# A change to a kernel

A Trainium2 kernel in raw Bass. Each change is traced through the code before it is run; then its result is given, and at the end why.

## The inputs

The reference program's inputs, by name, type and shape:

~~~text
x: float32 [16, 128, 256]
ctx_2048: float32 [16, 128, 256]
mask_BxS2_bk0: bool [16, 128]
L0_xattn_wq: float32 [256, 256]
L0_xattn_bq: float32 [256]
L0_xattn_wkv: float32 [512, 256]
L0_xattn_bkv: float32 [512]
L0_xattn_wp: float32 [256, 256]
L0_xattn_bp: float32 [256]
L0_ffn_attn_norm_w: float32 [256]
L0_ffn_q_w: float32 [2048, 256]
L0_ffn_k_w: float32 [512, 256]
L0_ffn_v_w: float32 [512, 256]
L0_ffn_o_w: float32 [256, 2048]
L0_ffn_q_norm_w: float32 [128]
L0_ffn_k_norm_w: float32 [128]
L0_ffn_ffn_norm_w: float32 [256]
L0_ffn_gate_w: float32 [8, 256]
L0_ffn_wg: float32 [8, 176, 256]
L0_ffn_wu: float32 [8, 176, 256]
L0_ffn_wd: float32 [8, 256, 176]
L1_ffn_w_gate: float32 [1024, 256]
L1_ffn_w_up: float32 [1024, 256]
L1_ffn_w_down: float32 [256, 1024]
L1_ffn_subln_weight: float32 [1024]
L2_xattn_q_w: float32 [256, 256]
L2_xattn_q_b: float32 [256]
L2_xattn_k_w: float32 [256, 256]
L2_xattn_k_b: float32 [256]
L2_xattn_v_w: float32 [256, 256]
L2_xattn_v_b: float32 [256]
L2_xattn_k_img_w: float32 [256, 256]
L2_xattn_k_img_b: float32 [256]
L2_xattn_v_img_w: float32 [256, 256]
L2_xattn_v_img_b: float32 [256]
L2_xattn_o_w: float32 [256, 256]
L2_xattn_o_b: float32 [256]
L2_xattn_norm_q_w: float32 [256]
L2_xattn_norm_k_w: float32 [256]
L2_xattn_norm_k_img_w: float32 [256]
L2_ffn_A: float32 [64, 16, 256]
L2_ffn_B: float32 [64, 256, 16]
L2_ffn_W: float32 [256, 256]
L2_ffn_bias: float32 [256]
L3_xattn_Wq: float32 [256, 256]
L3_xattn_bq: float32 [256]
L3_xattn_Wkv: float32 [256, 512]
L3_xattn_bkv: float32 [512]
L3_xattn_Wp: float32 [256, 256]
L3_xattn_bp: float32 [256]
L3_ffn_gate_w: float32 [8, 256]
L3_ffn_expert_gate: float32 [8, 176, 256]
L3_ffn_expert_up: float32 [8, 176, 256]
L3_ffn_expert_down: float32 [8, 256, 176]
L3_ffn_shared_gate: float32 [352, 256]
L3_ffn_shared_up: float32 [352, 256]
L3_ffn_shared_down: float32 [256, 352]
~~~

## The kernel

This version passes the check below. Parts that the changes do not touch are left out, as marked.

~~~python
from contextlib import ExitStack
import concourse.bass as bass
from concourse import mybir
F32 = mybir.dt.float32
BF16 = mybir.dt.bfloat16
U8 = mybir.dt.uint8
ALU = mybir.AluOpType
ACT = mybir.ActivationFunctionType
X = mybir.AxisListType.X
RMAX = bass.bass_isa.ReduceOp.max
RADD = bass.bass_isa.ReduceOp.add
P = 128
B = 16
D = 256
DC = D // P
NH, HD = 16, 16
GH, GKV, GD = 16, 4, 128
E, I, ISH = 8, 176, 352
# ... lines 19 to 21 left out
PAIR = 2
NI = B // PAIR
MAGIC = 12582912.0
NEG = -1.0e30
W_XATT0 = dict(wq=DC * D, wp=DC * D, wk=DC * 2 * D, wv=DC * D, bq=4, bk=4, bv=D, bp=D)
W_GQA = dict(wq=DC * GH * GD, wk=DC * GKV * GD, wv=DC * GKV * GD, wo=GH * D, norm=D,
             qn=GD, kn=GD, cos=GD // 2, sin=GD // 2)
W_MOE0 = dict(gate=DC * E, wg=DC * EI, wu=DC * EI, wd=EI // P * D, norm=D)
W_BIT = dict(wg=DC * F, wu=DC * F, wd=F // P * D, g=F)
W_XATT2 = dict(wq=DC * D, wk=DC * D, wv=DC * D, wo=DC * D, bq=D, bk=D, bv=D, bo=D, nq=D, nk=D)
W_ARROW = dict(a=DC * AR * RR, b=AR * RR // P * D, w=DC * D, bias=D)
W_QKV3 = dict(wq=DC * D, wk=DC * D, wv=DC * D, bq=D, bk=D, bv=D)
GU3 = EI + ISH
DN3 = -(-GU3 // P)
W_MOE3 = dict(wp=DC * D, bp=D, gate=DC * E, wg=DC * GU3, wu=DC * GU3, wd=DN3 * D)
def words(layout):
    return sum(layout.values())
# ... lines 39 to 42 left out
def semaphores(nc, ctx, phase, names):
    return {k: ctx.enter_context(nc.semaphore(phase + k)) for k in names.split()}
def end_phase(nc, sems):
    numbers = sorted(s.num for s in sems.values())
# ... lines 47 to 49 left out
def tiles(eng, t):
    n = [t * PAIR + (j + 1) for j in range(PAIR)]
    return n if isinstance(t, int) else [eng.snap(x) for x in n]
def overlapped(eng, body):
    body(0, None)
# ... lines 55 to 60 stand in the diff
def credit(nc, k, sems, **first):
    for c, (name, count) in enumerate(first.items()):
        nc.vector.memset(k["scratch"][:, 8 + c:9 + c], 0.0).then_inc(sems[name], count)
def xatt0(nc, k, x_in, x_out, ctx_T, arena, load_next):
    with ExitStack() as ctx:
        def sb(name, shape, dt=F32):
            return ctx.enter_context(nc.sbuf_tensor("xatt0_" + name, shape, dt))
        def w(name):
            return part(arena, W_XATT0, name)
# ... lines 70 to 86 stand in the diff
        mv = sb("mv", [P, PAIR, 2])
# ... lines 88 to 93 stand in the diff
        v = sb("v", [P, PAIR, NH, HD + 1])
        mx = sb("mx", [P, PAIR, 4, 4])
        pr = sb("pr", [P, PAIR, 4, 4, P])
        pT = sb("pT", [P, PAIR, 4, 4, P])
        rd = sb("rd", [P, PAIR, NH])
        o = sb("o", [P, PAIR, D])
        oT = sb("oT", [P, PAIR, DC, P])
        y = sb("y", [P, PAIR, D])
# ... lines 102 to 150 stand in the diff
            dve.wait_ge(s["wmax"], 2)
            nc.vector.tensor_scalar(wsm[:, :, 1], wsm[:, :, 0], 1.0 / 127.0, 1e-8, ALU.mult, ALU.max).then_inc(s["wscale"], 1)
            dve.wait_ge(s["wscale"], 1)
            nc.vector.reciprocal(wsm[:, :, 2], wsm[:, :, 1]).then_inc(s["wrecip"], 1)
            dve.wait_ge(s["wrecip"], 1)
            for c in range(2 * DC):
                src = w("wq" if c < DC else "wp").rearrange("p (c d) -> p c d", c=DC)[:, c % DC]
                nc.vector.tensor_scalar(wi[:, c], src, wsm[:, c, 2:3], MAGIC, ALU.mult, ALU.add).then_inc(s["wround"], 1)
# ... lines 159 to 165 stand in the diff
                    nc.vector.tensor_copy(wqT[:, ic, 8 * oc:8 * oc + 8, 0:HD],
                                          TP[:, 0, oc * DC + ic].rearrange("p (h d) -> p h d", d=HD))
                    last = nc.vector.tensor_copy(wpT[:, ic, oc * P:(oc + 1) * P], TP[:, 1, oc * DC + ic])
            last.then_inc(s["wt_done"], 1)
            def norm(j, n, turn):
                dve.wait_ge(s[f"x_loaded{j}"], turn * 16)
                nc.vector.bn_stats(st[:, j], xt[:, j]).then_inc(s["stats"], 1)
                hold(dve, k["scratch"][:, j:j + 1], s["stats"], n[j])
                nc.vector.bn_aggr(mv[:, j], st[:, j]).then_inc(s["mean"], 1)
                dve.wait_ge(s["mean"], n[j])
                nc.vector.tensor_scalar(sm[:, j, 0:1], mv[:, j, 1:2], 1e-5, None, ALU.add).then_inc(s["var"], 1)
            def quantise(j, n, turn):
                dve.wait_ge(s["rstd"], n[j])
                nc.vector.tensor_scalar(xn[:, j], xt[:, j], mv[:, j, 0:1], sm[:, j, 1:2], ALU.subtract, ALU.mult).then_inc(s["normed"], 1)
                dve.wait_ge(s["normed"], n[j])
                nc.vector.tensor_reduce(sm[:, j, 2:3], xn[:, j], X, ALU.max, apply_absolute_value=True).then_inc(s["amax"], 1)
                dve.wait_ge(s["amax"], n[j])
                nc.vector.tensor_scalar(sm[:, j, 3:4], sm[:, j, 2:3], 1.0 / 127.0, 1e-8, ALU.mult, ALU.max).then_inc(s["scale"], 1)
                dve.wait_ge(s["scale"], n[j])
                nc.vector.reciprocal(sm[:, j, 4:5], sm[:, j, 3:4]).then_inc(s["recip"], 1)
                dve.wait_ge(s["recip"], n[j])
                nc.vector.tensor_scalar(xn[:, j], xn[:, j], sm[:, j, 4:5], MAGIC, ALU.mult, ALU.add).then_inc(s["rounded"], 1)
                dve.wait_ge(s["rounded"], n[j])
                nc.vector.tensor_scalar(xn[:, j], xn[:, j], MAGIC, sm[:, j, 3:4], ALU.subtract, ALU.mult).then_inc(s["quantised"], 1)
            def keys(j, n, turn):
                dve.wait_ge(s["kT_psum"], n[j])
                nc.vector.tensor_tensor(kT[:, j], M[:, j].rearrange("p (c m) -> p c m", c=4),
# ... lines 193 to 203 stand in the diff
                nc.vector.tensor_reduce(mx[:, j], S, X, ALU.max).then_inc(s["row_max"], 1)
                dve.wait_ge(s["row_max"], n[j])
                for g in range(4):
                    last = nc.vector.tensor_tensor(pr[:, j, g], S[:, g], mx[:, j, g].unsqueeze(2).to_broadcast([P, 4, P]), ALU.subtract)
                last.then_inc(s["shifted"], 1)
            def output(j, n, turn):
                O = M[:, j, 0:NH * (HD + 1)].rearrange("p (h d) -> p h d", h=NH)
                dve.wait_ge(s["o_psum"], n[j])
                nc.vector.reciprocal(rd[:, j], O[:, :, HD]).then_inc(s["denom"], 1)
                dve.wait_ge(s["denom"], n[j])
                nc.vector.tensor_tensor(o[:, j].rearrange("p (h d) -> p h d", h=NH), O[:, :, 0:HD],
                                        rd[:, j].unsqueeze(2).to_broadcast([P, NH, HD]), ALU.mult).then_inc(s["o_norm"], 1)
# ... lines 216 to 219 left out
                dve.wait_ge(s["o_scale"], n[j])
                nc.vector.reciprocal(sm[:, j, 7:8], sm[:, j, 6:7]).then_inc(s["o_recip"], 1)
                dve.wait_ge(s["o_recip"], n[j])
                nc.vector.tensor_scalar(o[:, j], o[:, j], sm[:, j, 7:8], MAGIC, ALU.mult, ALU.add).then_inc(s["o_rounded"], 1)
                dve.wait_ge(s["o_rounded"], n[j])
# ... lines 225 to 238 stand in the diff
            for m in range(2):
                for oc in range(DC):
# ... lines 241 to 247 stand in the diff
                for c in range(4):
                    for ic in range(DC):
                        last = nc.tensor.matmul(M[:, j, c * P:(c + 1) * P], wk[:, ic, c * P:(c + 1) * P], ct[:, j, ic],
                                                start=ic == 0, stop=ic == DC - 1)
# ... lines 252 to 272 stand in the diff
            def scores(j, n, turn):
                pe.wait_ge(s["qT"], n[j])
                pe.wait_ge(s["shifted"], n[j])
                for c in range(4):
                    for g in range(4):
                        r = slice(32 * g, 32 * g + 32)
                        last = nc.tensor.matmul(S[:, g, c], qT[r, j, c], kT[r, j, c], start=True, stop=True)
                last.then_inc(s["s_psum"], 1)
            def turn_p(j, n, turn):
                pe.wait_ge(s["exped"], n[j])
                for g in range(4):
                    if g < 2:
                        pe.wait_ge(s["pT"], n[j] * 4 - 3)
                    else:
                        pe.wait_ge(s["pT"], n[j] * 4 + (g - 4))
                    for c in range(4):
                        last = nc.tensor.transpose(TP[:, g % 2, c], pr[:, j, g, c], k["ident"][:])
                    last.then_inc(s["pT_psum"], 1)
            def attend(j, n, turn):
                O = M[:, j, 0:NH * (HD + 1)].rearrange("p (h d) -> p h d", h=NH)
                pe.wait_ge(s["pT"], n[j] * 4 + 1)
                for c in range(4):
                    for g in range(4):
                        last = nc.tensor.matmul(O[:, 4 * c + g], pT[:, j, g, c], v[:, j, 4 * c + g], start=True, stop=True)
                last.then_inc(s["o_psum"], 1)
            def turn_o(j, n, turn):
                pe.wait_ge(s["o_quantised"], n[j])
                for ic in range(DC):
                    last = nc.tensor.transpose(M[:, j, ic * P:(ic + 1) * P], o[:, j, ic * P:(ic + 1) * P], k["ident"][:])
                last.then_inc(s["oT_psum"], 1)
            def project(j, n, turn):
                pe.wait_ge(s["oT"], n[j])
# ... lines 305 to 318 stand in the diff
    GROUPS = HQK // 4 + GH // 4
    SEQ = PAIR * GROUPS
    with ExitStack() as ctx:
        def sb(name, shape, dt=F32):
            return ctx.enter_context(nc.sbuf_tensor("gqa_" + name, shape, dt))
        def w(name):
            return part(arena, W_GQA, name)
        s = semaphores(nc, ctx, "gqa_", """
            mask_made tables weights_next x_loaded0 x_loaded1 stored0 stored1
            stats mean var rstd ms1 ms ms_eps rms normed scaled hT_psum hT k_psum k_copied v_psum v_copied
            q_psum q_copied squared summed q_eps q_rms rope_a rope_b roped qk_scaled
            turned evacuated s_psum row_max shifted exped row_sum row_recip p_norm oT_psum oT y_psum kept y""")
        BIG = k["psum"][:, 0:4, :]
        TP = k["psum"][:, 4:6, :].rearrange("p r (c m) -> p r c m", c=4)
        M = k["psum"][:, 6:8, :]
        rot = sb("rot", [P, 4, GD])
        cmask = sb("cmask", [P, 4, P], BF16)
        one = sb("one", [P, 1])
        xt = sb("xt", [P, PAIR, D])
        st = sb("st", [P, PAIR, 6])
        mv = sb("mv", [P, PAIR, 2])
        sm = sb("sm", [P, PAIR, 8])
        xn = sb("xn", [P, PAIR, D])
        xr = sb("xr", [P, PAIR, D])
# ... lines 343 to 349 left out
        pr = sb("pr", [P, PAIR, GH, P])
        pT = sb("pT", [P, PAIR, GH, P])
# ... lines 352 to 356 left out
        def _(sp):
            def body(front, back):
                if front is not None:
                    for j in range(PAIR):
                        sp.wait_ge(s["normed"], front * PAIR + 1)
                        sp.dma_start(xt[:, j], x_in[front * PAIR + j]).then_inc(s[f"x_loaded{j}"], 16)
                if back is not None:
                    m = tiles(sp, back)
                    for j in range(PAIR):
                        sp.wait_ge(s["y"], m[j] + 1)
                        sp.dma_start(hid_out[back * PAIR + j], y[:, j]).then_inc(s[f"stored{j}"], 16)
            overlapped(sp, body)
            for j in range(PAIR):
                sp.wait_ge(s[f"stored{j}"], (NI + 1) * 16)
            load_next(sp, s["weights_next"])
        @block.gpsimd
        def _(pool):
            nc.gpsimd.memset(one[:], 1.0)
# ... lines 375 to 378 left out
            def body(front, back):
                if front is not None:
                    n = tiles(pool, front)
                    for j in range(PAIR):
                        pool.wait_ge(s["var"], n[j])
                        nc.gpsimd.tensor_tensor(sm[:, j, 1:2], sm[:, j, 0:1], k["neg_half"][:], ALU.pow).then_inc(s["rstd"], 1)
                    for j in range(PAIR):
                        pool.wait_ge(s["ms_eps"], n[j])
                        nc.gpsimd.tensor_tensor(sm[:, j, 5:6], sm[:, j, 4:5], k["neg_half"][:], ALU.pow).then_inc(s["rms"], 1)
                    for j in range(PAIR):
                        pool.wait_ge(s["q_eps"], n[j])
                        nc.gpsimd.tensor_tensor(nq[:, j, 1], nq[:, j, 0], k["neg_half"][:].to_broadcast([P, HQK]), ALU.pow).then_inc(s["q_rms"], 1)
                        pool.wait_ge(s["roped"], n[j] + 1)
                        pool.wait_ge(s["q_rms"], n[j])
                        nc.gpsimd.tensor_tensor(ra[:, j], ra[:, j], nq[:, j, 1].unsqueeze(2).to_broadcast([P, HQK, GD]), ALU.mult).then_inc(s["qk_scaled"], 1)
                    for j in range(PAIR):
                        if back is not None:
                            pool.wait_ge(s["y"], n[j] - 1)
                        pool.wait_ge(s["normed"], n[j] + 1)
                        nc.gpsimd.tensor_tensor(xr[:, j], xn[:, j], one[:].to_broadcast([P, D]), ALU.mult).then_inc(s["kept"], 1)
            overlapped(pool, body)
        @block.scalar
        def _(act):
            def turned_h(j, n, t):
                act.wait_ge(s["hT_psum"], n[j])
                nc.scalar.copy(hT[:, j], M[:, j, 0:DC * P]).then_inc(s["hT"], 1)
            def keys(j, n, t):
                act.wait_ge(s["k_psum"], n[j])
                act.wait_ge(s["roped"], n[0])
                nc.scalar.copy(qs[:, j, GH:HQK], M[:, j]).then_inc(s["k_copied"], 1)
            def values(j, n, t, m):
# ... lines 410 to 413 left out
            def queries(j, n, t):
# ... lines 415 to 426 left out
            def exp(j, n, t):
                act.wait_ge(s["shifted"], n[j])
                nc.scalar.activation(pr[:, j], pr[:, j], ACT.Exp, scale=GD ** -0.5).then_inc(s["exped"], 1)
            def turned_p(j, n, t):
                evacuate(pT, j, t, GH // 4, PAIR * (HQK // 4) + j * (GH // 4))
# ... lines 432 to 434 left out
            def body(front, back):
                n = tiles(act, front) if front is not None else None
                m = tiles(act, back) if back is not None else None
                if back is not None:
                    turned_qk(0, m, back)
                if front is not None:
                    for stage in (turned_h, keys):
                        for j in range(PAIR):
                            stage(j, n, front)
                if back is not None:
                    turned_qk(1, m, back)
                    for j in range(PAIR):
                        exp(j, m, back)
                if front is not None:
                    queries(0, n, front)
                if back is not None:
                    for stage in (turned_p, attended):
                        for j in range(PAIR):
                            stage(j, m, back)
                if front is not None:
                    for j in range(PAIR):
                        values(j, n, front, m)
                    queries(1, n, front)
            overlapped(act, body)
        @block.vector
        def _(dve):
            credit(nc, k, s, y=1, oT=1, normed=1, roped=1, kept=2, evacuated=2, stored0=16, stored1=16)
            half = GD // 2
# ... lines 463 to 471 left out
            def norm(j, n, turn):
# ... lines 473 to 477 left out
                nc.vector.tensor_scalar(sm[:, j, 0:1], mv[:, j, 1:2], 1e-5, None, ALU.add).then_inc(s["var"], 1)
# ... lines 479 to 481 left out
                nc.vector.tensor_scalar(xn[:, j], xt[:, j], mv[:, j, 0:1], sm[:, j, 1:2], ALU.subtract, ALU.mult).then_inc(s["normed"], 1)
# ... lines 483 to 487 left out
            def scale(j, n, turn):
                dve.wait_ge(s["rms"], n[j])
                dve.wait_ge(s["normed"], n[j] + 1)
                nc.vector.scalar_tensor_tensor(h[:, j], xn[:, j], sm[:, j, 5:6], w("norm"), ALU.mult, ALU.mult).then_inc(s["scaled"], 1)
# ... lines 492 to 504 left out
            def softmax(j, n, turn):
# ... lines 506 to 519 left out
            def residual(j, n, turn):
# ... lines 521 to 524 left out
            def body(front, back):
                if front is not None:
                    n, turn = tiles(dve, front), front + 1
                    for stage in (norm, rms, scale):
                        for j in range(PAIR):
                            stage(j, n, turn)
                if back is not None:
                    m, before = tiles(dve, back), back + 1
                    for stage in (softmax, sums):
                        for j in range(PAIR):
                            stage(j, m, before)
                if front is not None:
                    for j in range(PAIR):
                        rope(j, n, turn)
                if back is not None:
                    for j in range(PAIR):
                        residual(j, m, before)
            overlapped(dve, body)
        @block.tensor
        def _(pe):
            pe.wait_ge(s["mask_made"], 2)
            wk, wv, wq = (w(m).rearrange("p (c o) -> p c o", c=DC) for m in ("wk", "wv", "wq"))
# ... lines 547 to 552 left out
            def keys(j, n, t):
# ... lines 554 to 557 left out
            def values(j, n, t):
# ... lines 559 to 562 left out
            def queries(j, n, t, m):
# ... lines 564 to 583 left out
            def scores(j, n, t):
# ... lines 585 to 595 left out
            def turn_p(j, n, t):
                pe.wait_ge(s["p_norm"], n[j])
                turn(pr, j, t, GH // 4, PAIR * (HQK // 4) + j * (GH // 4))
            def attend(j, n, t, front):
# ... lines 600 to 609 left out
            def project(j, n, t):
# ... lines 611 to 614 left out
            def body(front, back):
                n = tiles(pe, front) if front is not None else None
                m = tiles(pe, back) if back is not None else None
                def run(stages, count, t):
                    if t is not None:
                        for stage in stages:
                            for j in range(PAIR):
                                stage(j, count, t)
                if back is not None:
                    turn_qk(0, m, back)
                    scores(0, m, back)
                    if front is not None:
                        pe.wait_ge(s["y"], m[0])
                run((turn_h, keys), n, front)
                if back is not None:
                    turn_qk(1, m, back)
                    scores(1, m, back)
                run((values,), n, front)
                if front is not None:
                    queries(0, n, front, m)
                run((turn_p,), m, back)
                if back is not None:
                    for j in range(PAIR):
                        attend(j, m, back, n)
                if front is not None:
                    queries(1, n, front, m)
                if back is not None:
                    for j in range(PAIR):
                        pe.wait_ge(s["v_copied"], (n or m)[j])
                        project(j, m, back)
            overlapped(pe, body)
    end_phase(nc, s)
def moe(nc, k, layout, x_in, src_in, out, arena, load_next):
# ... lines 648 to 654 left out
    with ExitStack() as ctx:
        def sb(name, shape, dt=F32):
            return ctx.enter_context(nc.sbuf_tensor(("moe0_" if first else "moe3_") + name, shape, dt))
        def w(name):
            return part(arena, layout, name)
# ... lines 660 to 665 left out
        TP = k["psum"][:, 4:6, :].rearrange("p r (c m) -> p r c m", c=4)
        M = k["psum"][:, 6:8, :]
        index = sb("index", [P, 2, E])
        xt = sb("xt", [P, PAIR, D])
# ... lines 670 to 672 left out
        sm = sb("sm", [P, PAIR, 12])
# ... lines 674 to 704 left out
                        nc.gpsimd.tensor_tensor(xt[:, j], xt[:, j], w("bp"), ALU.add).then_inc(s["biased"], 1)
                for j in range(PAIR):
                    pool.wait_ge(s["var"], n[j])
                    nc.gpsimd.tensor_tensor(sm[:, j, 1:2], sm[:, j, 0:1], k["neg_half"][:], ALU.pow).then_inc(s["rstd"], 1)
# ... lines 709 to 714 left out
        def _(act):
            with act.Fori(0, NI) as i:
# ... lines 717 to 723 left out
                def exp(j):
                    act.wait_ge(s["shifted"], n[j])
                    nc.scalar.activation(rt[:, j, 1], rt[:, j, 0], ACT.Exp).then_inc(s["exped"], 1)
# ... lines 727 to 750 left out
        def _(dve):
# ... lines 752 to 757 left out
            def project(j, n, turn):
# ... lines 759 to 761 left out
            def stats(j, n, turn):
# ... lines 763 to 773 left out
                    nc.vector.tensor_scalar(sm[:, j, 0:1], sm[:, j, 2:3], 1e-6, None, ALU.add).then_inc(s["var"], 1)
                else:
                    nc.vector.tensor_scalar(sm[:, j, 0:1], mv[:, j, 1:2], 1e-5, None, ALU.add).then_inc(s["var"], 1)
            def norm(j, n, turn):
                dve.wait_ge(s["rstd"], n[j])
                if first:
                    nc.vector.scalar_tensor_tensor(tok[:, j], ht[:, j], sm[:, j, 1:2], w("norm"), ALU.mult, ALU.mult).then_inc(s["tok"], 1)
# ... lines 781 to 787 left out
                nc.vector.tensor_scalar(rt[:, j, 0], L, sm[:, j, 3:4], None, ALU.subtract).then_inc(s["shifted"], 1)
# ... lines 789 to 824 left out
            def residual(j, n, turn):
# ... lines 826 to 840 left out
        def _(pe):
# ... lines 842 to 844 left out
            with pe.Fori(0, NI) as i:
# ... lines 846 to 851 left out
                def project(j):
# ... lines 853 to 895 left out
def xmask(nc, k, x_in, x_out, ctx_T, ctx_rows, masks, load_next):
    with ExitStack() as ctx:
        def sb(name, shape, dt=F32):
            return ctx.enter_context(nc.sbuf_tensor("xmask_" + name, shape, dt))
# ... lines 900 to 903 left out
        M = k["psum"][:, 6:8, :]
        xt = sb("xt", [P, PAIR, D])
        ct = sb("ct", [P, PAIR, DC, P])
# ... lines 907 to 912 left out
        sm = sb("sm", [P, PAIR, 8])
        xn = sb("xn", [P, PAIR, D])
        xT = sb("xT", [P, PAIR, DC, P])
        pr = sb("pr", [P, PAIR, P])
        pT = sb("pT", [P, PAIR, P])
# ... lines 918 to 933 left out
                    nc.gpsimd.tensor_tensor(sm[:, j, 1:2], sm[:, j, 0:1], k["neg_half"][:], ALU.pow).then_inc(s["rstd"], 1)
        @block.scalar
        def _(act):
            with act.Fori(0, NI) as i:
# ... lines 938 to 941 left out
                def turned_x(j):
                    act.wait_ge(s["xT_psum"], n[j])
                    nc.scalar.copy(xT[:, j], M[:, j, 0:DC * P]).then_inc(s["xT"], 1)
                def exp(j):
                    act.wait_ge(s["bias"], n[j])
                    nc.scalar.activation(pr[:, j], pr[:, j], ACT.Exp, bias=sm[:, j, 3:4], scale=D ** -0.5,
                                         accum_out=sm[:, j, 4:5]).then_inc(s["exped"], 1)
                def turned_p(j):
                    act.wait_ge(s["pT_psum"], n[j])
                    nc.scalar.copy(pT[:, j], M[:, j, P:2 * P]).then_inc(s["pT"], 1)
# ... lines 952 to 960 left out
        def _(dve):
            credit(nc, k, s, y=1, stored0=16, stored1=16)
            def norm(j, n, turn):
# ... lines 964 to 968 left out
                nc.vector.tensor_scalar(sm[:, j, 0:1], mv[:, j, 1:2], 1e-5, None, ALU.add).then_inc(s["var"], 1)
# ... lines 970 to 975 left out
                nc.vector.tensor_scalar(xn[:, j], xt[:, j], mv[:, j, 0:1], sm[:, j, 1:2], ALU.subtract, ALU.mult).then_inc(s["normed"], 1)
            def softmax(j, n, turn):
                dve.wait_ge(s["s_psum"], n[j])
                nc.vector.tensor_tensor(pr[:, j], M[:, j, 0:P], mf[:, j], ALU.mult).then_inc(s["kept"], 1)
# ... lines 980 to 992 left out
            def residual(j, n, turn):
# ... lines 994 to 1003 left out
        def _(pe):
            with pe.Fori(0, NI) as i:
                n, turn = tiles(pe, i), pe.snap(i + 1)
                def turn_x(j):
# ... lines 1008 to 1011 left out
                def scores(j):
# ... lines 1013 to 1017 left out
                def turn_p(j):
                    pe.wait_ge(s["exped"], n[j])
                    nc.tensor.transpose(M[:, j, P:2 * P], pr[:, j], k["ident"][:]).then_inc(s["pT_psum"], 1)
                def attend(j):
# ... lines 1022 to 1029 left out
def bit(nc, k, x_in, x_out, arena, load_next):
# ... lines 1031 to 1034 left out
    with ExitStack() as ctx:
        def sb(name, shape, dt=F32):
            return ctx.enter_context(nc.sbuf_tensor("bit_" + name, shape, dt))
        def w(name):
            return part(arena, W_BIT, name)
# ... lines 1040 to 1046 left out
        M = k["psum"][:, 6:8, :]
        MB = M.rearrange("p j c -> p (j c)").bitcast(BF16).rearrange("p (j c) -> p j c", j=PAIR)
        TP = k["psum"][:, 4:6, :].rearrange("p j c -> p (j c)").bitcast(BF16).rearrange("p (j c m) -> p j c m", j=PAIR, m=P)
# ... lines 1050 to 1052 left out
        xt = sb("xt", [P, PAIR, D])
        st = sb("st", [P, PAIR, 6])
        mv = sb("mv", [P, PAIR, 2])
        sm = sb("sm", [P, PAIR, 24])
        xn = sb("xn", [P, PAIR, D])
        xq = sb("xq", [P, PAIR, D], BF16)
        xT = sb("xT", [P, PAIR, DC, P], BF16)
# ... lines 1060 to 1081 left out
                    nc.gpsimd.tensor_tensor(sm[:, j, 1:2], sm[:, j, 0:1], k["neg_half"][:], ALU.pow).then_inc(s["rstd"], 1)
# ... lines 1083 to 1087 left out
                    nc.gpsimd.tensor_tensor(sm[:, j, 12:13], sm[:, j, 11:12], k["neg_half"][:], ALU.pow).then_inc(s["rstd2"], 1)
        @block.scalar
        def _(act):
            with act.Fori(0, NI) as i:
                n = tiles(act, i)
                def turned_x(j):
                    act.wait_ge(s["xT_psum"], n[j])
                    nc.scalar.copy(xT[:, j], MB[:, j, 0:DC * P]).then_inc(s["xT"], 1)
# ... lines 1096 to 1118 left out
        def _(dve):
# ... lines 1120 to 1139 left out
            def norm(j, n, turn):
# ... lines 1141 to 1145 left out
                nc.vector.tensor_scalar(sm[:, j, 0:1], mv[:, j, 1:2], 1e-5, None, ALU.add).then_inc(s["var"], 1)
            def quantise(j, n, turn):
                dve.wait_ge(s["rstd"], n[j])
                nc.vector.tensor_scalar(xn[:, j], xt[:, j], mv[:, j, 0:1], sm[:, j, 1:2], ALU.subtract, ALU.mult).then_inc(s["normed"], 1)
                dve.wait_ge(s["normed"], n[j])
                nc.vector.tensor_reduce(sm[:, j, 2:3], xn[:, j], X, ALU.max, apply_absolute_value=True).then_inc(s["amax"], 1)
# ... lines 1152 to 1156 left out
                nc.vector.tensor_scalar(xn[:, j], xn[:, j], sm[:, j, 4:5], MAGIC, ALU.mult, ALU.add).then_inc(s["rounded"], 1)
                dve.wait_ge(s["rounded"], n[j])
                nc.vector.tensor_scalar(xq[:, j], xn[:, j], MAGIC, None, ALU.subtract).then_inc(s["quantised"], 1)
# ... lines 1160 to 1197 left out
            def residual(j, n, turn):
# ... lines 1199 to 1213 left out
        def _(pe):
# ... lines 1215 to 1217 left out
            with pe.Fori(0, NI) as i:
                n = tiles(pe, i)
                def turn_x(j):
# ... lines 1221 to 1248 left out
def xatt2(nc, k, x_in, x_out, ctx_T, arena, load_next):
    GROUPS = 2 + 4
    SEQ = PAIR * GROUPS
    with ExitStack() as ctx:
        def sb(name, shape, dt=F32):
            return ctx.enter_context(nc.sbuf_tensor("xatt2_" + name, shape, dt))
        def w(name):
            return part(arena, W_XATT2, name)
# ... lines 1257 to 1260 left out
        S = k["psum"][:, 0:4, :].rearrange("p g (c m) -> p g c m", c=4)
        TP = k["psum"][:, 4:6, :].rearrange("p r (c m) -> p r c m", c=4)
        M = k["psum"][:, 6:8, :]
        bqk = arena[:, 4 * DC * D:4 * DC * D + 2 * D]
        nqk = arena[:, 4 * DC * D + 4 * D:4 * DC * D + 6 * D]
        xt = sb("xt", [P, PAIR, D])
        ct = sb("ct", [P, PAIR, DC, P])
        st = sb("st", [P, PAIR, 6])
        mv = sb("mv", [P, PAIR, 2])
        sm = sb("sm", [P, PAIR, 8])
        xn = sb("xn", [P, PAIR, D])
        xb = sb("xb", [P, PAIR, D])
        xT = sb("xT", [P, PAIR, DC, P])
# ... lines 1274 to 1279 left out
        pr = sb("pr", [P, PAIR, 4, 4, P])
        pT = sb("pT", [P, PAIR, 4, 4, P])
        rd = sb("rd", [P, PAIR, NH])
        o = sb("o", [P, PAIR, D])
        oT = sb("oT", [P, PAIR, DC, P])
# ... lines 1285 to 1302 left out
                    nc.gpsimd.tensor_tensor(sm[:, j, 1:2], sm[:, j, 0:1], k["neg_half"][:], ALU.pow).then_inc(s["rstd"], 1)
# ... lines 1304 to 1308 left out
                    nc.gpsimd.tensor_tensor(sm[:, j, 6:8], sm[:, j, 4:6], k["neg_half"][:].to_broadcast([P, 2]), ALU.pow).then_inc(s["rms"], 1)
        @block.scalar
        def _(act):
            with act.Fori(0, NI) as i:
                n = tiles(act, i)
                def turned_x(j):
                    act.wait_ge(s["xT_psum"], n[j])
                    nc.scalar.copy(xT[:, j], M[:, j, 0:DC * P]).then_inc(s["xT"], 1)
# ... lines 1317 to 1325 left out
                def exp(j):
                    act.wait_ge(s["shifted"], n[j] + 1)
                    nc.scalar.activation(pr[:, j], pr[:, j], ACT.Exp, scale=HD ** -0.5).then_inc(s["exped"], 1)
                def turned_p(j):
                    for g in range(4):
                        evacuate(pT[:, j, g], 2 * PAIR + 4 * j + g)
                def turned_o(j):
                    act.wait_ge(s["oT_psum"], n[j])
                    nc.scalar.copy(oT[:, j], M[:, j, 0:DC * P]).then_inc(s["oT"], 1)
# ... lines 1335 to 1343 left out
        def _(dve):
            credit(nc, k, s, y=1, shifted=1, evacuated=2, stored0=16, stored1=16)
            dve.wait_ge(s["padded"], 1)
            def norm(j, n, turn):
# ... lines 1348 to 1352 left out
                nc.vector.tensor_scalar(sm[:, j, 0:1], mv[:, j, 1:2], 1e-5, None, ALU.add).then_inc(s["var"], 1)
            def scaled(j, n, turn):
                dve.wait_ge(s["rstd"], n[j])
                nc.vector.tensor_scalar(xn[:, j], xt[:, j], mv[:, j, 0:1], sm[:, j, 1:2], ALU.subtract, ALU.mult).then_inc(s["normed"], 1)
# ... lines 1357 to 1359 left out
            def values(j, n, turn):
# ... lines 1361 to 1376 left out
            def softmax(j, n, turn):
# ... lines 1378 to 1383 left out
            def output(j, n, turn):
# ... lines 1385 to 1390 left out
            def residual(j, n, turn):
# ... lines 1392 to 1401 left out
        def _(pe):
            wq, wk, wv, wo = (w(m).rearrange("p (c o) -> p c o", c=DC) for m in ("wq", "wk", "wv", "wo"))
            with pe.Fori(0, NI) as i:
                n, loop = tiles(pe, i), pe.snap(i + 1)
                def turn_x(j):
# ... lines 1407 to 1417 left out
                def values(j):
# ... lines 1419 to 1431 left out
                def scores(j):
# ... lines 1433 to 1439 left out
                def turn_p(j):
# ... lines 1441 to 1443 left out
                def attend(j):
# ... lines 1445 to 1451 left out
                def turn_o(j):
# ... lines 1453 to 1456 left out
                def project(j):
# ... lines 1458 to 1466 left out
def arrow(nc, k, x_in, x_out, arena, load_next):
# ... lines 1468 to 1470 left out
    with ExitStack() as ctx:
        def sb(name, shape, dt=F32):
            return ctx.enter_context(nc.sbuf_tensor("arrow_" + name, shape, dt))
        def w(name):
            return part(arena, W_ARROW, name)
# ... lines 1476 to 1479 left out
        V = k["psum"][:, 0:4, :].rearrange("p (j b) c -> p j (b c)", j=PAIR)
        TP = k["psum"][:, 4:6, :].rearrange("p r (c m) -> p r c m", c=4)
        M = k["psum"][:, 6:8, :]
        index = sb("index", [P, AR])
        count = sb("count", [P, TOP])
        xt = sb("xt", [P, PAIR, D])
        st = sb("st", [P, PAIR, 6])
        mv = sb("mv", [P, PAIR, 2])
        sm = sb("sm", [P, PAIR, 4])
        xn = sb("xn", [P, PAIR, D])
        xb = sb("xb", [P, PAIR, D])
        xT = sb("xT", [P, PAIR, DC, P])
# ... lines 1492 to 1514 left out
                    nc.gpsimd.tensor_tensor(sm[:, j, 1:2], sm[:, j, 0:1], k["neg_half"][:], ALU.pow).then_inc(s["rstd"], 1)
# ... lines 1516 to 1519 left out
        def _(act):
            with act.Fori(0, NI) as i:
                n = tiles(act, i)
                def turned_x(j):
                    act.wait_ge(s["xT_psum"], n[j])
                    nc.scalar.copy(xT[:, j], M[:, j, 0:DC * P]).then_inc(s["xT"], 1)
# ... lines 1526 to 1547 left out
        def _(dve):
            credit(nc, k, s, y=1, vecs=1, evacuated=2, stored0=16, stored1=16)
            dve.wait_ge(s["tables"], 1)
            def norm(j, n, turn):
# ... lines 1552 to 1556 left out
                nc.vector.tensor_scalar(sm[:, j, 0:1], mv[:, j, 1:2], 1e-5, None, ALU.add).then_inc(s["var"], 1)
            def scaled(j, n, turn):
                dve.wait_ge(s["rstd"], n[j])
                nc.vector.tensor_scalar(xn[:, j], xt[:, j], mv[:, j, 0:1], sm[:, j, 1:2], ALU.subtract, ALU.mult).then_inc(s["normed"], 1)
# ... lines 1561 to 1590 left out
            def residual(j, n, turn):
# ... lines 1592 to 1601 left out
        def _(pe):
            a, wt = (w(m).rearrange("p (c o) -> p c o", c=DC) for m in ("a", "w"))
            b = w("b").rearrange("p (c o) -> p c o", c=AC)
            with pe.Fori(0, NI) as i:
                n = tiles(pe, i)
                def turn_x(j):
# ... lines 1608 to 1639 left out
def qkv3(nc, k, x_in, ctx_T, qT_out, step_out, KT, vbuf, vmax, arena, load_next):
    W3 = 3 * 32
    with ExitStack() as ctx:
        def sb(name, shape, dt=F32):
            return ctx.enter_context(nc.sbuf_tensor("qkv3_" + name, shape, dt))
        def w(name):
            return part(arena, W_QKV3, name)
# ... lines 1647 to 1653 left out
        M = k["psum"][:, 6:8, :]
        bqk = arena[:, 3 * DC * D:3 * DC * D + 2 * D]
        xt = sb("xt", [P, PAIR, D])
        ct = sb("ct", [P, PAIR, DC, P])
        st = sb("st", [P, PAIR, 6])
        mv = sb("mv", [P, PAIR, 2])
        sm = sb("sm", [P, PAIR, 2])
        xn = sb("xn", [P, PAIR, D])
        xT = sb("xT", [P, PAIR, DC, P])
# ... lines 1663 to 1669 left out
        qT = sb("qT", [W3, PAIR, NH, P], BF16)
        kT = sb("kT", [W3, PAIR, NH // 2, P], BF16)
# ... lines 1672 to 1698 left out
                    nc.gpsimd.tensor_tensor(sm[:, j, 1:2], sm[:, j, 0:1], k["neg_half"][:], ALU.pow).then_inc(s["rstd"], 1)
# ... lines 1700 to 1703 left out
                def turned_x(j):
                    act.wait_ge(s["xT_psum"], n[j])
                    nc.scalar.copy(xT[:, j], M[:, j, 0:DC * P]).then_inc(s["xT"], 1)
# ... lines 1707 to 1737 left out
                nc.vector.tensor_scalar(sm[:, j, 0:1], mv[:, j, 1:2], 1e-5, None, ALU.add).then_inc(s["var"], 1)
            def scaled(j, n, turn):
                dve.wait_ge(s["rstd"], n[j])
                nc.vector.tensor_scalar(xn[:, j], xt[:, j], mv[:, j, 0:1], sm[:, j, 1:2], ALU.subtract, ALU.mult).then_inc(s["normed"], 1)
# ... lines 1742 to 1747 left out
                nc.vector.tensor_reduce(amax, qk[:, j], X, ALU.max, apply_absolute_value=True).then_inc(s["amax"], 1)
# ... lines 1749 to 1758 left out
                nc.vector.tensor_scalar(qk[:, j], qk[:, j], MAGIC, MAGIC, ALU.add, ALU.subtract).then_inc(s["rounded"], 1)
# ... lines 1760 to 1830 left out
def attend3(nc, k, qT_in, step_in, out, KT, vbuf, vmax, load_next):
    W3 = 3 * 32
    UK = B * P // 2
    UC = UK // P
# ... lines 1835 to 1838 left out
    with ExitStack() as ctx:
        def sb(name, shape, dt=F32):
            return ctx.enter_context(nc.sbuf_tensor("attend3_" + name, shape, dt))
# ... lines 1842 to 1845 left out
        S = k["psum"][:, 0:6, :].rearrange("p (u b) c -> p u (b c)", b=2)
# ... lines 1847 to 1888 left out
            def exp(i, u):
                j, h = u // UN, u % UN // 2
                if u % 2 == 0:
                    act.wait_ge(s["bias"], i * (TU // 2) + (u // 2 + 1))
                act.wait_ge(s["rounded"], i * TU + (u + 1))
                nc.scalar.activation(ex[:, u % 4], S[:, slot(u)], ACT.Exp, bias=mx[:, j, h, 3:4], scale=sq[:, j, h:h + 1],
                                     accum_out=sums[:, j, u % 2, h:h + 1]).then_inc(s["exped"], 1)
# ... lines 1896 to 1898 left out
            def body(i, first):
                for u in range(TU):
                    exp(i, u)
                    if u >= 2:
                        turned(i, u - 2)
                    elif not first:
                        turned(i - 1, TU - 2 + u)
# ... lines 1906 to 1955 left out
            def body(i, first):
                for u in range(0, TU, 2):
                    j = u // UN
                    if u % UN == 0:
                        prepare(i, j)
                    earlier = (i, u - 2) if u >= 2 else None if first else (i - 1, TU - 2)
                    maximum(i, u)
                    if earlier:
                        rounding(*earlier)
                    maximum(i, u + 1)
                    bias(i, u + 1)
                    if u % UN == 4 and not (first and j == 0):
                        finish(*((i, j - 1) if j else (i - 1, PAIR - 1)))
                    if earlier:
                        rounding(earlier[0], earlier[1] + 1)
# ... lines 1971 to 2009 left out
            def body(i, first):
                for u in range(TU):
                    score(i, u)
                    if u >= LAG:
                        turn(i, u - LAG)
                    elif not first:
                        turn(i - 1, TU - LAG + u)
                    if u > LAG:
                        attend(i, u - LAG - 1)
                    elif not first:
                        attend(i - 1, TU - LAG - 1 + u)
# ... lines 2021 to 2161 left out
~~~

## The check

Each version is built for the chip and then run in the instruction-level simulator with its race detector on. The run must end, and the outputs must be finite and agree with the reference within bounds. A version can fail by a data race, a semaphore race, a deadlock, NaN or inf, wrong values, a read of memory that it has not written, or a refusal by the build. The simulator fills memory that was never written with NaN and refuses most reads of bytes that still belong to an earlier tile.

## Change 1, to the kernel above

~~~diff
--- before.py
+++ after.py
@@ -55,6 +55,15 @@
     with eng.Fori(1, NI) as i:
         body(i, eng.snap(i - 1))
     body(None, NI - 1)
+def halves(eng, front, back):
+    def half(t):
+        n = tiles(eng, t) if t is not None else None
+        def run(stage, *js):
+            if t is not None:
+                for j in js:
+                    stage(j, n, t + 1)
+        return run
+    return half(front), half(back)
 def hold(dve, scratch, sem, value):
     dve.wait_ge(sem, value)
     dve.memset(scratch, 0.0)
@@ -70,17 +79,19 @@
         ready = k["ready"]
         s = semaphores(nc, ctx, "xatt0_", """
             wmax wscale wrecip wround wq_int wt_psum wt_done weights_next
-            x_loaded0 x_loaded1 c_loaded0 c_loaded1 stored0 stored1 stats mean var rstd normed amax scale recip rounded quantised
+            x_loaded0 x_loaded1 c_loaded0 c_loaded1 stored0 stored1 stats mean var rstd normed amax scale recip rounded quantised kept
             kT_psum kT v_psum v biased xT_psum xT qT_psum qT s_psum row_max shifted exped
             pT_psum pT o_psum denom o_norm o_amax o_scale o_recip o_rounded o_quantised oT_psum oT
             y_psum y""")
         S = k["psum"][:, 0:4, :].rearrange("p g (c m) -> p g c m", c=4)
         TP = k["psum"][:, 4:6, :].rearrange("p r (c m) -> p r c m", c=4)
+        V = k["psum"][:, 4:6, :]
         M = k["psum"][:, 6:8, :]
         wsm = sb("wsm", [P, 2 * DC, 3])
         wi = sb("wi", [P, 2 * DC, D])
         wqT = sb("wqT", [P, DC, NH, 32])
         wpT = sb("wpT", [P, DC, D])
+        one = sb("one", [P, 1])
         xt = sb("xt", [P, PAIR, D])
         ct = sb("ct", [P, PAIR, DC, P])
         st = sb("st", [P, PAIR, 6])
@@ -88,6 +99,7 @@
         sm = sb("sm", [P, PAIR, 8])
         xn = sb("xn", [P, PAIR, D])
         xb = sb("xb", [P, PAIR, D])
+        xr = sb("xr", [P, PAIR, D])
         xT = sb("xT", [P, PAIR, DC, P])
         qT = sb("qT", [P, PAIR, 4, P])
         kT = sb("kT", [P, PAIR, 4, P])
@@ -102,49 +114,69 @@
         block = ctx.enter_context(nc.Block())
         @block.sync
         def _(sp):
-            with sp.Fori(0, NI) as i:
-                n = tiles(sp, i)
-                for j in range(PAIR):
-                    sp.wait_ge(s["y"], i * PAIR + 1)
-                    sp.dma_start(ct[:, j], ctx_T[i * PAIR + j]).then_inc(s[f"c_loaded{j}"], 16)
-                    sp.dma_start(xt[:, j], x_in[i * PAIR + j]).then_inc(s[f"x_loaded{j}"], 16)
+            def body(front, back):
+                if front is not None:
+                    for j in range(PAIR):
+                        sp.wait_ge(s["v"], front * PAIR + 1)
+                        sp.wait_ge(s["biased"], front * PAIR + 1)
+                        sp.dma_start(ct[:, j], ctx_T[front * PAIR + j]).then_inc(s[f"c_loaded{j}"], 16)
+                        sp.dma_start(xt[:, j], x_in[front * PAIR + j]).then_inc(s[f"x_loaded{j}"], 16)
+                if back is not None:
+                    m = tiles(sp, back)
+                    for j in range(PAIR):
+                        sp.wait_ge(s["y"], m[j] + 1)
+                        sp.dma_start(x_out[back * PAIR + j], y[:, j]).then_inc(s[f"stored{j}"], 16)
+            overlapped(sp, body)
+            for j in range(PAIR):
+                sp.wait_ge(s[f"stored{j}"], (NI + 1) * 16)
             load_next(sp, s["weights_next"])
         @block.gpsimd
         def _(pool):
             nc.gpsimd.memset(wqT[:], 0.0)
             nc.gpsimd.memset(v[:], 1.0).then_inc(s["wt_done"], 1)
-            with pool.Fori(0, NI) as i:
-                n, turn = tiles(pool, i), pool.snap(i + 1)
-                for j in range(PAIR):
-                    pool.wait_ge(s["var"], n[j])
-                    nc.gpsimd.tensor_tensor(sm[:, j, 1:2], sm[:, j, 0:1], k["neg_half"][:], ALU.pow).then_inc(s["rstd"], 1)
-                    pool.wait_ge(s[f"x_loaded{j}"], turn * 16)
-                    nc.gpsimd.tensor_tensor(xb[:, j], xt[:, j], w("bp"), ALU.add).then_inc(s["biased"], 1)
+            nc.gpsimd.memset(one[:], 1.0).then_inc(s["wt_done"], 1)
+            def body(front, back):
+                if front is not None:
+                    n, turn = tiles(pool, front), front + 1
+                    for j in range(PAIR):
+                        pool.wait_ge(s["var"], n[j])
+                        nc.gpsimd.tensor_tensor(sm[:, j, 1:2], sm[:, j, 0:1], k["neg_half"][:], ALU.pow).then_inc(s["rstd"], 1)
+                    for j in range(PAIR):
+                        pool.wait_ge(s[f"x_loaded{j}"], turn * 16)
+                        pool.wait_ge(s["kept"], n[j])
+                        nc.gpsimd.tensor_tensor(xb[:, j], xt[:, j], w("bp"), ALU.add).then_inc(s["biased"], 1)
+                    for j in range(PAIR):
+                        if back is not None:
+                            pool.wait_ge(s["y"], n[j] - 1)
+                        pool.wait_ge(s["biased"], n[j] + 1)
+                        nc.gpsimd.tensor_tensor(xr[:, j], xb[:, j], one[:].to_broadcast([P, D]), ALU.mult).then_inc(s["kept"], 1)
+            overlapped(pool, body)
         @block.scalar
         def _(act):
-            with act.Fori(0, NI) as i:
-                n = tiles(act, i)
-                for j in range(PAIR):
-                    act.wait_ge(s["xT_psum"], n[j])
-                    nc.scalar.copy(xT[:, j], M[:, j, 0:DC * P]).then_inc(s["xT"], 1)
-                for j in range(PAIR):
-                    act.wait_ge(s["shifted"], n[j] + 1)
-                    nc.scalar.activation(pr[:, j], pr[:, j], ACT.Exp, scale=HD ** -0.5).then_inc(s["exped"], 1)
-                for j in range(PAIR):
-                    for g in range(4):
-                        act.wait_ge(s["pT_psum"], n[j] * 4 + (g - 3))
-                        nc.scalar.copy(pT[:, j, g], TP[:, g % 2]).then_inc(s["pT"], 1)
-                for j in range(PAIR):
-                    act.wait_ge(s["oT_psum"], n[j])
-                    nc.scalar.copy(oT[:, j], M[:, j, 0:DC * P]).then_inc(s["oT"], 1)
-                for j in range(PAIR):
-                    act.wait_ge(s["y"], n[j] + 1)
-                    act.dma_start(x_out[i * PAIR + j], y[:, j]).then_inc(s[f"stored{j}"], 16)
-            for j in range(PAIR):
-                act.wait_ge(s[f"stored{j}"], (NI + 1) * 16)
+            def turned_x(j, n, t):
+                act.wait_ge(s["xT_psum"], n[j])
+                nc.scalar.copy(xT[:, j], M[:, j, 0:DC * P]).then_inc(s["xT"], 1)
+            def exp(j, n, t):
+                act.wait_ge(s["shifted"], n[j] + 1)
+                nc.scalar.activation(pr[:, j], pr[:, j], ACT.Exp, scale=HD ** -0.5).then_inc(s["exped"], 1)
+            def turned_p(j, n, t):
+                for g in range(4):
+                    act.wait_ge(s["pT_psum"], n[j] * 4 + (g - 3))
+                    nc.scalar.copy(pT[:, j, g], TP[:, g % 2]).then_inc(s["pT"], 1)
+            def turned_o(j, n, t):
+                act.wait_ge(s["oT_psum"], n[j])
+                nc.scalar.copy(oT[:, j], M[:, j, 0:DC * P]).then_inc(s["oT"], 1)
+            def body(front, back):
+                f, b = halves(act, front, back)
+                b(exp, 0)
+                f(turned_x, 0, 1)
+                b(exp, 1)
+                b(turned_p, 0, 1)
+                b(turned_o, 0, 1)
+            overlapped(act, body)
         @block.vector
         def _(dve):
-            credit(nc, k, s, y=1, shifted=1, pT=1, stored0=16, stored1=16)
+            credit(nc, k, s, y=1, v=1, biased=1, kept=2, shifted=1, pT=1, stored0=16, stored1=16)
             for m, name in enumerate(("wq", "wp")):
                 nc.vector.tensor_reduce(wsm[:, m * DC:(m + 1) * DC, 0], w(name).rearrange("p (c d) -> p c d", c=DC),
                                         X, ALU.max, apply_absolute_value=True).then_inc(s["wmax"], 1)
@@ -159,7 +191,7 @@
             for c in range(2 * DC):
                 dve.wait_ge(s["wround"], c + 1)
                 nc.vector.tensor_scalar(wi[:, c], wi[:, c], MAGIC, wsm[:, c, 1:2], ALU.subtract, ALU.mult).then_inc(s["wq_int"], 1)
-            dve.wait_ge(s["wt_done"], 1)
+            dve.wait_ge(s["wt_done"], 2)
             dve.wait_ge(s["wt_psum"], 1)
             for ic in range(DC):
                 for oc in range(DC):
@@ -193,11 +225,11 @@
                                         w("bk").unsqueeze(2).to_broadcast([P, 4, P]), ALU.add).then_inc(s["kT"], 1)
             def values(j, n, turn):
                 dve.wait_ge(s["v_psum"], n[j])
-                nc.vector.tensor_tensor(v[:, j, :, 0:HD], M[:, j, 0:D].rearrange("p (h d) -> p h d", d=HD),
+                nc.vector.tensor_tensor(v[:, j, :, 0:HD], V[:, j, 0:D].rearrange("p (h d) -> p h d", d=HD),
                                         w("bv").rearrange("p (h d) -> p h d", d=HD), ALU.add).then_inc(s["v"], 1)
             def queries(j, n, turn):
                 dve.wait_ge(s["qT_psum"], n[j])
-                nc.vector.tensor_tensor(qT[:, j], M[:, j].rearrange("p (c m) -> p c m", c=4),
+                nc.vector.tensor_tensor(qT[:, j], V[:, j].rearrange("p (c m) -> p c m", c=4),
                                         w("bq").unsqueeze(2).to_broadcast([P, 4, P]), ALU.add).then_inc(s["qT"], 1)
             def softmax(j, n, turn):
                 dve.wait_ge(s["s_psum"], n[j])
@@ -225,14 +257,24 @@
                 nc.vector.tensor_scalar(o[:, j], o[:, j], MAGIC, sm[:, j, 6:7], ALU.subtract, ALU.mult).then_inc(s["o_quantised"], 1)
             def residual(j, n, turn):
                 dve.wait_ge(s["y_psum"], n[j])
-                dve.wait_ge(s["biased"], n[j])
+                dve.wait_ge(s["kept"], n[j] + 2)
                 dve.wait_ge(s[f"stored{j}"], turn * 16)
-                nc.vector.tensor_tensor(y[:, j], M[:, j, 0:D], xb[:, j], ALU.add).then_inc(s["y"], 1)
-            with dve.Fori(0, NI) as i:
-                n, turn = tiles(dve, i), dve.snap(i + 1)
-                for stage in (norm, keys, quantise, values, queries, softmax, output, residual):
-                    for j in range(PAIR):
-                        stage(j, n, turn)
+                nc.vector.tensor_tensor(y[:, j], M[:, j, 0:D], xr[:, j], ALU.add).then_inc(s["y"], 1)
+            def body(front, back):
+                f, b = halves(dve, front, back)
+                f(norm, 0, 1)
+                b(softmax, 0)
+                f(keys, 0)
+                f(quantise, 0)
+                b(softmax, 1)
+                f(keys, 1)
+                f(quantise, 1)
+                b(output, 0)
+                f(values, 0, 1)
+                b(output, 1)
+                f(queries, 0, 1)
+                b(residual, 0, 1)
+            overlapped(dve, body)
         @block.tensor
         def _(pe):
             pe.wait_ge(s["wq_int"], 2 * DC)
@@ -241,7 +283,7 @@
                     for ic in range(DC):
                         last = nc.tensor.transpose(TP[:, m, oc * DC + ic], wi[:, m * DC + oc, ic * P:(ic + 1) * P], k["ident"][:])
             last.then_inc(s["wt_psum"], 1)
-            pe.wait_ge(s["wt_done"], 2)
+            pe.wait_ge(s["wt_done"], 3)
             def keys(j, n, turn):
                 pe.wait_ge(s[f"c_loaded{j}"], turn * 16)
                 wk = w("wk").rearrange("p (c o) -> p c o", c=DC)
@@ -252,21 +294,21 @@
                 last.then_inc(s["kT_psum"], 1)
             def values(j, n, turn):
                 wv = w("wv").rearrange("p (c o) -> p c o", c=DC)
-                pe.wait_ge(s["kT"], n[j])
                 for ic in range(DC):
-                    last = nc.tensor.matmul(M[:, j, 0:D], ct[:, j, ic], wv[:, ic], start=ic == 0, stop=ic == DC - 1)
+                    last = nc.tensor.matmul(V[:, j, 0:D], ct[:, j, ic], wv[:, ic], start=ic == 0, stop=ic == DC - 1)
                 last.then_inc(s["v_psum"], 1)
             def turn_x(j, n, turn):
                 pe.wait_ge(s["quantised"], n[j])
-                pe.wait_ge(s["v"], n[j])
+                pe.wait_ge(s["kT"], n[j])
                 for ic in range(DC):
                     last = nc.tensor.transpose(M[:, j, ic * P:(ic + 1) * P], xn[:, j, ic * P:(ic + 1) * P], k["ident"][:])
                 last.then_inc(s["xT_psum"], 1)
             def queries(j, n, turn):
                 pe.wait_ge(s["xT"], n[j])
+                pe.wait_ge(s["v"], n[j] + 1)
                 for c in range(4):
                     for ic in range(DC):
-                        last = nc.tensor.matmul(M[:, j, c * P:(c + 1) * P],
+                        last = nc.tensor.matmul(V[:, j, c * P:(c + 1) * P],
                                                 wqT[:, ic, 4 * c:4 * c + 4].rearrange("p h d -> p (h d)"), xT[:, j, ic],
                                                 start=ic == 0, stop=ic == DC - 1)
                 last.then_inc(s["qT_psum"], 1)
@@ -305,14 +347,23 @@
                 for ic in range(DC):
                     last = nc.tensor.matmul(M[:, j, 0:D], oT[:, j, ic], wpT[:, ic], start=ic == 0, stop=ic == DC - 1)
                 last.then_inc(s["y_psum"], 1)
-            with pe.Fori(0, NI) as i:
-                n, turn = tiles(pe, i), pe.snap(i + 1)
-                for j in range(PAIR):
-                    if j == 0:
-                        pe.wait_ge(s["y"], i * PAIR + 1)
-                for stage in (keys, values, turn_x, queries, scores, turn_p, attend, turn_o, project):
-                    for j in range(PAIR):
-                        stage(j, n, turn)
+            def body(front, back):
+                f, b = halves(pe, front, back)
+                b(scores, 0)
+                if back is not None:
+                    pe.wait_ge(s["y"], back * PAIR + 1)
+                f(keys, 0, 1)
+                b(scores, 1)
+                f(turn_x, 0, 1)
+                b(turn_p, 0, 1)
+                if front is not None:
+                    pe.wait_ge(s["xT"], (front + 1) * PAIR)
+                b(attend, 0, 1)
+                f(values, 0, 1)
+                f(queries, 0, 1)
+                b(turn_o, 0, 1)
+                b(project, 0, 1)
+            overlapped(pe, body)
     end_phase(nc, s)
 def gqa(nc, k, x_in, hid_out, arena, load_next):
     HQK = GH + GKV
~~~

### Trace

1. The hunks, in order.
- `halves`: helper, calls `stage(j, n, t + 1)`, skips a None side.
- New semaphore `kept`; `V` is PSUM banks 4-5, the bytes of `TP`; new SBUF `one`, `xr`.
- SP: loads wait on `v` and `biased`; stores move here from ACT.
- Pool: `one` memset (`wt_done`), `xb` waits on `kept`, copy `xb` to `xr`.
- ACT: stages reordered under `overlapped`.
- DVE: credits `v=1, biased=1, kept=2`; `wt_done` 2; `values` and `queries` read `V`; `residual` reads `xr`; new order.
- PE: `wt_done` 3; `values` loses its `kT` wait and writes `V`; `turn_x` waits on `kT`; `queries` waits on `v` and writes `V`; new order.

2. Counts. Trip t has front t and back t-1, so n = [2t+1, 2t+2] and m = [2t-1, 2t]. With credits, `y` = 1 + residuals done, `v` = 1 + values, `biased` = 1 + adds, `kept` = 2 + copies, `pT` = 1 + copies. `wt_done` gets two Pool increments and then DVE's, which follows its wait for 2, so PE's 3 is the full count. `credit` now uses scratch columns 8 to 15; the shape of `scratch` is left out.

3. SP loads. Does `ct[:, 1]` get overwritten early? At t=1 the wait is `v >= 3`, both DVE `values` of trip 0, which waited on `v_psum` of PE `values`, the last reader of `ct`. `biased >= 3` covers both Pool reads of `xt`. DVE's `norm` and `quantise` reads of `xt` are followed by waits on their own increments before `values`. At t=7 the value 15 is reached after trip 6. Closed by those two waits.

4. Stores. `y >= m[j] + 1` means tile m[j] is written. `residual` with turn = back+1 waits `stored{j} >= turn * 16`: credit 16 plus `back` stores, so the previous store of `y[:, j]` has landed. The final 144 is 16 + 8·16, which matches.

5. Pool. `kept >= n[j]`: at t=1, j=0, the value 3 is the copy of tile 1 out of `xb[:, 0]`, so the overwrite is ordered. The copy waits `biased >= n[j] + 1` (its own add) and `y >= n[j] - 1`: at t=1, j=0, the value 2 is the residual of tile 1, the reader of `xr[:, 0]`. `residual` waits `kept >= m[j] + 2`, the copy of its own tile from the trip before, so no cycle forms. `one` is written by the Pool memset. Pool never waits on `wt_done`, but its `var` wait follows DVE's `wt_done >= 2`, which orders the first read. All Pool operands are in SBUF.

6. Bank 6 and 7 (`M`) at the top of a trip. PE runs `pe.wait_ge(s["y"], back * PAIR + 1)` and then `keys` 0, 1. In trip t the previous readers are the residuals of back t-2 run in trip t-1, tiles up to 2t-2, needing `y >= 2t-1`. The wait is (t-1)·2+1 = 2t-1. At t=1 it is 1, the credit, while `M` was last read by ACT `turned_x` of trip 0, covered by `xT >= 2` in that trip. At t=2 it is 3. The count is exact.

7. `M` within a trip. `turn_x` waits `kT >= n[j]`, DVE's read of the keys. `attend` follows `xT >= (front + 1) * PAIR`, both ACT copies. `turn_o` waits on `o_quantised`, after DVE's reads of `O`; `project` waits on `oT`. In the last trip (front None) `attend` follows the `y >= 15` wait. Each reuse has its wait.

8. Banks 4 and 5, `values` after `turn_p`. PE `values` has no wait. It follows `attend(1)`, which waits `pT >= m[1] * 4 + 1`: at t=1 that is 9, all eight ACT copies out of `TP`. In trip 0 it follows `wt_done >= 3`, which covers DVE's weight copies from `TP`. `queries` waits `v >= n[j] + 1`, DVE's read of `V[:, j]`. Each group starts with `start=True` and the groups are sequential. Sound.

9. Banks 4 and 5, `turn_p` of the next trip over the queries. Trip 1: `scores(0)` waits `qT >= 1`, `scores(1)` waits `qT >= 2`, both before `turn_p`, so both DVE reads of `V` are finished.

10. `qT`, `kT`, `v` in SBUF are now shared between front and back with one slot per j. Take `kT[:, 0]` in trip 1. PE `scores(0)` reads it; DVE `keys(0)` writes it after `softmax(0)`, which waited `s_psum >= 1`. For j=1, `keys(1)` follows `softmax(1)`, which waited `s_psum >= 2`. `qT` is written later in the trip, after both. Ordered.

11. `v[:, j]`. PE `attend(j)` reads it for the back tile; DVE `values(j)` writes it for the front tile after `v_psum >= n[j]`. DVE has waited `o_psum >= m[0]` in `output(0)`, which covers `attend(0)`. For `values(1)`, `output(1)` comes later, so DVE has no direct wait on `attend(1)`. Is it ordered? `v_psum` is attached to the last matmul of PE `values`, issued after the `attend(1)` matmuls. The Trainium skill, page "TensorE: Matmul & The Clock Gate", states that matmuls start and end in program order and that one increment on the last is sound. So `v_psum` implies `attend(1)` has ended; `v` is the moving operand there. `attend` reading `v` of the earlier trip: `queries` waited `v >= n[j] + 1` on PE.

12. `pr`, `pT`, `xn`, `xT`, `sm`. `softmax(j)` in trip t writes `pr[:, j]`, last read by `turn_p` in trip t-1; `s_psum` comes from later matmuls. ACT writes `pT` after `pT_psum` of later transposes than the earlier `attend`. `quantise` rewrites `xn` after `keys(j)` waited on `kT_psum` of a later PE group. `xT` is rewritten after `xT_psum`, later than the earlier `queries`. Front uses `sm` columns 0-4, `output` shows 6-7; part of `output` is left out. `scores` waits `shifted >= m[j]`, the previous softmax on `S`.

13. Deadlock, trip 1. DVE `norm` needs only loads, released by trip 0. `softmax(0)` takes `scores(0)`; PE `keys`; DVE `keys(0)`, `quantise(0)` with Pool `rstd`; PE `scores(1)` needs `shifted >= 2`, given by `softmax(0)`. ACT `exp(0)`, then `turned_x` needs PE `turn_x(1)`, which needs `quantise(1)`, after `softmax(1)`, available. `exp(1)`, `turn_p` with `turned_p`, `attend`, `output(0)`, `values`, `output(1)`, `queries`, `turn_o`, `project`, `residual` then follow. Does SP block? Its trip-1 store waits on `y`, delaying the trip-2 loads until residuals of trip 1 finish; those need no trip-2 load. Pool's trip-1 copy waits for the same residuals. No cycle.

14. Build. `t + 1` passes an unsnapped expression, used as `turn * 16` in waits; the Trainium skill does not say how such a wait value is limited. SBUF grows by 2052 bytes a partition. Each DVE op keeps one PSUM input.

15. Weighing. Every reuse traced has a wait with the exact count, and the trips progress to the end. The riskiest new access is DVE `values(1)` overwriting `v[:, 1]` ahead of `output(1)`, closed by `dve.wait_ge(s["v_psum"], n[j])` together with in-order matmul completion. The version is expected to pass.

Verdict before the run: it passes the check (chance of passing: 77 in 100).

### Result

The version passed the check.

## Why change 1 passed

A near version failed with a data race:

~~~text
RaceCondition: Single-core race (core 0)
READ(xatt0_xb) without proper synchronization with prior op WRITE(xatt0_xb) which is Pool instruction #23, but this READ is only synchronized with Pool instructions through #22.
Prior Instruction I-187 :  PL TensorTensor wait:S[xatt0_kept]>=R[Pool_tmp_173] out=[dt.float32@xatt0_xb_set:[[512, 128], [1, 256]]] in=[dt.float32@xatt0_xt_set:[[512, 128], [1, 256]], dt.float32@arena0_set+2824:[[8720, 128], [1, 256]]] op=AluOpType.add  update:S[xatt0_biased]++1
[cut]
~~~

From that version to this one:

~~~diff
--- before.py
+++ after.py
@@ -260,5 +260,5 @@
                 dve.wait_ge(s["kept"], n[j] + 2)
                 dve.wait_ge(s[f"stored{j}"], turn * 16)
-                nc.vector.tensor_tensor(y[:, j], M[:, j, 0:D], xb[:, j], ALU.add).then_inc(s["y"], 1)
+                nc.vector.tensor_tensor(y[:, j], M[:, j, 0:D], xr[:, j], ALU.add).then_inc(s["y"], 1)
             def body(front, back):
                 f, b = halves(dve, front, back)
~~~

The overlap puts the front tile's bias add and the back tile's `residual` in the same trip, with one slot per j. The copy `xr` separates them. `residual` reads `xr[:, j]` after `dve.wait_ge(s["kept"], n[j] + 2)`, which is the copy of its own tile. Pool overwrites `xr[:, j]` only after `pool.wait_ge(s["y"], n[j] - 1)`, the residual of the tile two earlier. Pool overwrites `xb[:, j]` after `pool.wait_ge(s["kept"], n[j])`, which covers only the copy.

The near version has `residual` reading `xb[:, j]`. In trip 1, with n = [3, 4], Pool's add into `xb[:, 0]` needs `kept >= 3`, met in trip 0, so it writes tile 3. The message names that add, I-187, by its `kept` wait and `biased` increment. The reader is cut off from the message, but the one line that differs is the read in `residual`, and the only other reader of `xb`, Pool's copy, waits on `biased`. For tile 1, the wait `kept >= 3` in `residual` says nothing about the newer add. Without the overlap, `residual` waited `biased >= n[j]`, and the next `xt` load waited on `y`.

The rule comes from the message: a read must be synchronised with the latest write of those bytes. By the code, tile 1 would likely also receive tile 3's term on a chip (not run). The simulator pass settles nothing about the chip.

The trace in hindsight. The forecast was right. Step 5 decided the place the near version broke: it tied the `xb` overwrite to `kept >= n[j]`, the `xr` overwrite to `y >= n[j] - 1`, and `residual` to `kept >= m[j] + 2`. Step 15 ranked `values(1)` riskier instead.

Steps 2 (`scratch` shape) and 12 (part of `output`) rested on left-out lines; step 14 left the unsnapped `t + 1` open. The run settles these: the build accepts the eight credits and `turn * 16`, and the race detector accepts step 11's ordering through `v_psum`.

To carry over. When a loop is overlapped so that a late stage of one tile runs in the same trip as an early stage of the next, check each single-slot buffer the late stage reads. Confirm either that the early stage's overwrite is ordered after that read, as for `v[:, 1]` through `v_psum`, or that the late stage reads a kept copy, as `xr` here, whose overwrite is ordered after that read, here by the wait on the late stage's increment.
